# A change to a kernel

A Trainium2 kernel in raw Bass for eight cores. Each change is traced through the code before it is run; then its result is given, and at the end why.

## The inputs

The reference program's inputs, by name, type and shape, before any split over the cores:

~~~text
L0_attn_hidden_states: float32 [16, 2048, 1024]
L0_attn_Wq: float32 [1024, 1024]
L0_attn_bq: float32 [1024]
L0_attn_Wk: float32 [1024, 1024]
L0_attn_bk: float32 [1024]
L0_attn_Wv: float32 [1024, 1024]
L0_attn_bv: float32 [1024]
L0_attn_Wo: float32 [1024, 1024]
L0_attn_bo: float32 [1024]
L0_attn_rel_k: float32 [41, 64]
L0_attn_rel_v: float32 [41, 64]
L0_ffn_rhs: float32 [1024, 1024]
L1_attn_Wq: float32 [256, 1024]
L1_attn_Wk: float32 [256, 1024]
L1_attn_Wv: float32 [1024, 1024]
L1_attn_Wo: float32 [1024, 1024]
L1_attn_gamma: float32 [16]
L1_attn_beta: float32 [16]
L1_ffn_w_gate: float32 [4096, 1024]
L1_ffn_w_up: float32 [4096, 1024]
L1_ffn_w_down: float32 [1024, 4096]
~~~

## The kernel

This version passes the check below. Parts that the changes do not touch are left out, as marked.

~~~python
import numpy as np
import ml_dtypes
from contextlib import ExitStack
import concourse.bass as bass
import concourse.mybir as mybir
from concourse.bass_utils import run_bass_kernel_spmd
F32 = mybir.dt.float32
BF16 = mybir.dt.bfloat16
F8 = mybir.dt.float8e4
ALU = mybir.AluOpType
AT = mybir.ActivationFunctionType
AX = mybir.AxisListType
# ... lines 13 to 22 left out
WCH = 2048
WITEM = [(n, o) for n in ("wg", "wu", "wd") for o in range(0, 8 * INNER, WCH)]
MAGIC = 12582912.0
# ... lines 26 to 35 left out
    def sem(self, name):
        if name not in self.named:
            self.named[name] = self.nc.alloc_semaphore(name=name)
        return self.named[name]
# ... lines 40 to 100 left out
def constants(pr):
# ... lines 102 to 120 left out
    keep("sws", [128, 4], F32)
# ... lines 122 to 124 left out
    with ExitStack() as ps:
# ... lines 126 to 132 left out
        with nc.Block() as blk:
            def pool_prog(g):
# ... lines 135 to 140 left out
                g.memset(t["cst"][:, 1:2], MAGIC)
# ... lines 142 to 165 left out
            def dve_prog(v):
                v.wait_ge(c_zero, 1)
                v.wait_ge(c_ld, 16 * 16)
                v.tensor_scalar(t["rkd"][:], relk[:], relk[:, 0:1], None, ALU.subtract)
                v.tensor_scalar(t["bk0"][:], bk[:], relk[:, 0:1], None, ALU.add)
                v.tensor_scalar(t["bk40"][:], bk[:], relk[:, 40:41], None, ALU.add)
                v.tensor_tensor(t["rvd"][:], rvf[:], rv0f[:], ALU.subtract)
                v.tensor_tensor(t["dva"][:, 0:64], rv40b[:], rv0b[:], ALU.subtract)
                v.tensor_tensor(t["dvb"][:, 64:128], rv40b[:], rv0b[:], ALU.subtract).then_inc(c_done, 1)
            blk.vector(dve_prog)
    return t
def phase_qkv(pr, t):
    nc, d = pr.nc, pr.d
    with ExitStack() as ps:
# ... lines 180 to 218 left out
        with nc.Block() as blk:
# ... lines 220 to 228 left out
            def sp_prog(s):
# ... lines 230 to 243 left out
                for G in range(NG):
# ... lines 245 to 248 left out
                    for r in range(4):
                        if 4 * (G + 1) + r + 1 < NTILE:
                            load(4 * (G + 1) + r + 1)
                        for p in (2 * r, 2 * r + 1):
                            n = G * 8 + p
                            cols = slice(qt * 512, (qt + 1) * 512)
                            s.wait_ge(ev_act, 3 * n + 1)
                            s.dma_start(out=d["h_q"].ap()[sq, p, :, cols], in_=qst[n % 2][:]).then_inc(q_st[n % 2], 16)
                            s.wait_ge(ev_act, 3 * n + 2)
                            s.dma_start(out=d["h_k0"].ap()[sq, p, :, cols], in_=k0st[n % 2][:]).then_inc(k0_st[n % 2], 16)
                            s.wait_ge(ev_act, 3 * n + 3)
                            s.dma_start(out=d["h_k40"].ap()[sq, p, :, cols], in_=k40st[n % 2][:]).then_inc(k40_st[n % 2], 16)
# ... lines 261 to 366 left out
            def dve_prog(v):
# ... lines 368 to 373 left out
                def norm(g):
                    c = slice(g, g + 1)
# ... lines 376 to 378 left out
                    v.tensor_scalar(nmr[:, c], mv[:, 2 * g:2 * g + 1], -1.0, rstd[:, c],
                                    ALU.mult, ALU.mult).then_inc(rstd_ok, 1)
                    v.tensor_scalar(xn[:], xt[g % 3][:], mv[:, 2 * g:2 * g + 1], rstd[:, c], ALU.subtract, ALU.mult)
# ... lines 382 to 384 left out
                    v.tensor_scalar(t["ls0"][:, c], amax[:, c], 1e-12, 1.0 / 127.0, ALU.max, ALU.mult)
# ... lines 386 to 388 left out
                    v.tensor_scalar(xs[:], xn[:], rq[:, c], MAGIC, ALU.mult, ALU.add)
# ... lines 390 to 392 left out
                    v.tensor_scalar(xqb[g % 2][:], xs[:], MAGIC, None, ALU.subtract).then_inc(xqb_ok, 1)
                v.wait_ge(v_ld, 50)
                v.tensor_tensor(vrow40[:], vrow0[:], rvu[:], ALU.add)
                v.drain()
                v.tensor_tensor(vrow0[:], vrow0[:], rvt[:], ALU.add)
                v.drain()
                stats(0)
                for g in range(4):
                    stats(g + 1)
                    norm(g)
                for G in range(NG):
                    for r in range(4):
                        g = 4 * (G + 1) + r
                        if g < NTILE:
                            if g + 1 < NTILE:
                                stats(g + 1)
                            norm(g)
                        m = 4 * G + r
                        if m >= 2:
                            v.wait_ge(v0_st[m % 2], 16 * (m // 2))
                            v.wait_ge(v40_st[m % 2], 16 * (m // 2))
                        for hf in range(2):
                            v.wait_ge(v_ok, 2 * m + hf + 1)
                            for dst, row, last in ((v0st, vrow0, False), (v40st, vrow40, True)):
                                ins = v.tensor_tensor(
                                    AP(dst[m % 2], hf * 4 * 192, [[NPAIR * 192, 128], [192, 4], [128, 2], [1, 64]]),
                                    pv[hf][:].rearrange("p (a b c) -> p a b c", b=2, c=64),
                                    row[:, hf * 512:(hf + 1) * 512].rearrange("p (a b c) -> p a b c", b=2, c=64), ALU.add)
                            ins.then_inc(v_ev, 1)
            blk.vector(dve_prog)
NU = 64
def window(qt, ci):
    lo = max(qt * 512, ci * 128 - 32)
    hi = min(qt * 512 + 512, ci * 128 + 160)
    return (lo, hi) if lo < hi else None
def mask_window(qt, ci):
    lo = max(qt * 512, ci * 128 - 32)
    hi = min(qt * 512 + 512, ci * 128 + 128)
    return (lo, hi) if lo < hi else None
def phase_attn(pr, t):
    nc, d = pr.nc, pr.d
    NP = NSEQ * NPAIR
    N = NP * NU
    UN = [(qt, ci) for qt in range(4) for ci in range(NT)]
    WIN = [window(qt, ci) for qt, ci in UN]
    MSK = [mask_window(qt, ci) for qt, ci in UN]
    nwin = np.cumsum([w is not None for w in WIN])
    nmsk = np.cumsum([m is not None for m in MSK])
    wins = lambda u: int(nwin[-1]) * (u // NU) + int(nwin[u % NU])
    msks = lambda u: int(nmsk[-1]) * (u // NU) + int(nmsk[u % NU])
    NA = 4
    REL_AT, FLIP_AT, BAND_AT = (8, 9, 11, 12), (26, 28), (50, 52, 54, 56)
    EV_AT, INV_AT, FAR_AT = 2, 23, 14
    FILL_AT = [k for k in range(31, 39) for _ in range(2)] + [k for k in range(45, 53) for _ in range(2)]
    with ExitStack() as ps:
        qq = [pr.sbuf(ps, f"b_q{i}", [128, T], BF16) for i in range(2)]
        k0 = [pr.sbuf(ps, f"b_k0{i}", [128, T], BF16) for i in range(2)]
        k40 = [pr.sbuf(ps, f"b_k40{i}", [128, T], BF16) for i in range(2)]
        v0 = [pr.sbuf(ps, f"b_v0{i}", [128, NT * 192], BF16) for i in range(2)]
        v40 = [pr.sbuf(ps, f"b_v40{i}", [128, NT * 192], BF16) for i in range(2)]
        tt = [[pr.sbuf(ps, f"b_t{i}{h}", [128, NT * TBLK], BF16) for h in range(2)] for i in range(2)]
        rsb = pr.sbuf(ps, "b_rsb", [128, 2 * NT * TBLK], BF16)
        ex = [pr.sbuf(ps, f"b_ex{i}", [128, 1024], BF16) for i in range(NA)]
        am = [pr.sbuf(ps, f"b_am{i}", [128, 2 * 160], BF16) for i in range(3)]
        strip = [pr.sbuf(ps, f"b_strip{i}", [128, NT * 2 * 192], BF16) for i in range(2)]
        ab = pr.sbuf(ps, "b_ab", [128, NT * 2 * MR], BF16)
        abt = pr.sbuf(ps, "b_abt", [2 * MR, T], BF16)
        abs_ = pr.sbuf(ps, "b_abs", [2 * MR, T], BF16)
        ea = [pr.sbuf(ps, f"b_ea{i}", [128, T], F32) for i in range(2)]
        eb = [pr.sbuf(ps, f"b_eb{i}", [128, T], F32) for i in range(2)]
        zc = pr.sbuf(ps, "b_zc", [128, 32], F32)
        zr = pr.sbuf(ps, "b_zr", [128, 32], F32)
        rz = pr.sbuf(ps, "b_rz", [128, T], F32)
        of = [pr.sbuf(ps, f"b_of{i}", [128, 512], F32) for i in range(2)]
        ob = pr.sbuf(ps, "b_ob", [128, T], BF16)
        sc = [pr.psum(ps, f"b_sc{i}", [128, 1024]) for i in range(2)]
        oo = [pr.psum(ps, f"b_oo{i}", [128, 512]) for i in range(4)]
        relb, flipb, bandb = oo[2:4], [b[:].bitcast(BF16) for b in oo[0:2]], oo[0:2]
        NW = len(WITEM)
        wf = [pr.sbuf(ps, f"b_wf{i}", [128, WCH], F32) for i in range(2)]
        wc = pr.sbuf(ps, "b_wc", [128, WCH], BF16)
        w8 = [pr.sbuf(ps, f"b_w8{i}", [128, WCH], F8) for i in range(2)]
# ... lines 475 to 486 stand in the diff
        mk_ok, wn_ok, ev_ok = pr.sem("b_mk_ok"), pr.sem("b_wn_ok"), pr.sem("b_ev_ok")
        r_ok, r_ev, t_wr, t_ld, tf_ok = (pr.sem("b_r_ok"), pr.sem("b_r_ev"), pr.sem("b_t_wr"),
                                         pr.sem("b_t_ld"), pr.sem("b_tf_ok"))
        s_wr, a_ld, at_ok, at_ev = pr.sem("b_s_wr"), pr.sem("b_a_ld"), pr.sem("b_at_ok"), pr.sem("b_at_ev")
        at_wr, at_ld = pr.sem("b_at_wr"), pr.sem("b_at_ld")
        z_wr, z_ld, zr_ok, zr_wr, rz_ld = (pr.sem("b_z_wr"), pr.sem("b_z_ld"), pr.sem("b_zr_ok"),
                                           pr.sem("b_zr_wr"), pr.sem("b_rz_ld"))
        bd_ok, fin_ok, o_st = pr.sem("b_bd_ok"), pr.sem("b_fin_ok"), pr.sem("b_o_st")
        with nc.Block() as blk:
            def pool_prog(g):
                g.memset(ones[:], 1.0)
                g.memset(strip[0][:], 0.0)
                g.memset(strip[1][:], 0.0).then_inc(z_ok, 1)
                for n in ("wo", "wqk2", "wv2", "wo2"):
                    g.dma_start(out=d["h_" + n].ap(), in_=d[n].ap()).then_inc(cast_ok, 16)
                def fetch(n):
                    if n >= 2 * NW:
                        return
                    nm, o = WITEM[n % NW]
                    g.dma_start(out=wf[n % 2][:], in_=d[nm].ap()[:, o:o + WCH]).then_inc(wf_ld[n % 2], 16)
                def turn(n):
                    if n < NW:
                        g.wait_ge(ws_ok, n + 1)
# ... lines 510 to 524 stand in the diff
                    for v in range(NU):
                        if P >= 8 and v in CLIP_AT:
                            clip(6 * (P - 8) + CLIP_AT.index(v) // 2, CLIP_AT.index(v) % 2)
                        if v in FREE_AT[P // 8]:
                            turn(6 * P + FREE_AT[P // 8].index(v))
                        if WIN[v] is None:
                            continue
                        u = P * NU + v
                        qt, ci = UN[v]
                        lo, hi = WIN[v]
                        o = lo - (ci * 128 - 32)
                        g.wait_ge(ex_ok, u + 1)
                        if P >= 2:
                            g.wait_ge(s_wr, 16 * 4 * (P - 1))
                        g.tensor_copy(
                            AP(strip[P % 2], ci * 384 + o, [[NT * 384, 128], [192, 2], [1, hi - lo]]),
                            AP(ex[u % NA], lo - qt * 512, [[1024, 128], [512, 2], [1, hi - lo]])).then_inc(wn_ok, 1)
                g.wait_ge(cast_ok, 64)
                for i in range(2):
                    g.wait_ge(w8_st[i], 16 * NW // 2)
            blk.gpsimd(pool_prog)
            def sp_prog(s):
                def load_q(P):
                    i, sq, p = P % 2, P // NPAIR, P % NPAIR
                    if P >= 2:
                        s.wait_ge(qk_ok, NU * (P - 1))
                    s.dma_start(out=qq[i][:], in_=d["h_q"].ap()[sq, p]).then_inc(q_ld[i], 16)
                def load(P):
                    i, sq, p = P % 2, P // NPAIR, P % NPAIR
                    if P >= 2:
                        s.wait_ge(av_ok, NU * (P - 1))
                    s.dma_start(out=k0[i][:], in_=d["h_k0"].ap()[sq, p]).then_inc(qk_ld[i], 16)
                    s.dma_start(out=k40[i][:], in_=d["h_k40"].ap()[sq, p]).then_inc(qk_ld[i], 16)
                    s.dma_start(out=v0[i][:], in_=d["h_v0"].ap()[sq, p]).then_inc(v_ld[i], 16)
                    s.dma_start(out=v40[i][:], in_=d["h_v40"].ap()[sq, p]).then_inc(v_ld[i], 16)
                def skew_out(P):
                    i = P % 2
                    s.wait_ge(r_ev, 4 * (P + 1))
                    for h in range(2):
                        s.dma_start(out=AP(d["h_t"].ap().tensor, (i * 2 + h) * 128 * TROW + 12,
                                           [[TROW + 1, 128], [1, NT * TBLK]]),
                                    in_=rsb[:, h * NT * TBLK:(h + 1) * NT * TBLK]).then_inc(t_wr, 16)
                def skew_in(P):
                    i = P % 2
                    s.wait_ge(t_wr, 32 * (P + 1))
                    if P >= 2:
                        s.wait_ge(qk_ok, NU * (P - 1))
                    for h in range(2):
                        s.dma_start(out=tt[i][h][:], in_=d["h_t"].ap()[i, h, :, 0:NT * TBLK]).then_inc(t_ld, 16)
                def strips(P, qt):
                    a, b = max(4 * qt - 1, 0), (NT if qt == 3 else 4 * qt + 3)
                    s.wait_ge(wn_ok, wins(P * NU + qt * 16 + 15))
                    s.dma_start(out=d["h_strip"].ap()[P % 2, :, a * 384:b * 384],
                                in_=strip[P % 2][:, a * 384:b * 384]).then_inc(s_wr, 16)
                def sums(P):
                    i = P % 2
                    s.wait_ge(ev_ok, 8 * (P + 1))
                    s.dma_start(out=d["h_z"].ap()[P, 0:1, :], in_=ea[i][64:65, :]).then_inc(z_wr, 16)
                    s.dma_start(out=d["h_z"].ap()[P, 1:2, :], in_=eb[i][0:1, :]).then_inc(z_wr, 16)
                def diag(P):
                    s.wait_ge(s_wr, 16 * 4 * (P + 1))
                    if P >= 1:
                        s.wait_ge(at_ok, 2 * P)
                    for h in range(2):
                        s.dma_start(out=AP(ab, h * MR, [[NT * 2 * MR, 128], [2 * MR, NT], [1, MR]]),
                                    in_=AP(d["h_strip"].ap().tensor, (P % 2) * 128 * NT * 384 + h * 192 + 12,
                                           [[NT * 384 + 1, 128], [384, NT], [1, MR]])).then_inc(a_ld, 16)
                def sums_in(P):
                    s.wait_ge(z_wr, 32 * (P + 1))
                    if P >= 1:
                        s.wait_ge(zr_ok, P)
                    s.dma_start(out=zc[:].rearrange("p (a b) -> p a b", b=16),
                                in_=AP(d["h_z"].ap().tensor, P * 2 * T, [[16, 128], [T, 2], [1, 16]])).then_inc(z_ld, 16)
                def inverse(P):
                    s.wait_ge(zr_ok, P + 1)
                    s.dma_start(out=AP(d["h_rz"].ap().tensor, P * 2 * T, [[16, 128], [T, 2], [1, 16]]),
                                in_=zr[:].rearrange("p (a b) -> p a b", b=16)).then_inc(zr_wr, 16)
                    s.wait_ge(zr_wr, 16 * (P + 1))
                    if P >= 1:
                        s.wait_ge(fin_ok, 4 * P)
                    for h in range(2):
                        s.dma_start(out=rz[64 * h:64 * h + 64, :],
                                    in_=AP(d["h_rz"].ap().tensor, (P * 2 + h) * T, [[0, 64], [1, T]])).then_inc(rz_ld, 16)
                def shift_out(P):
                    s.wait_ge(at_ev, 2 * (P + 1))
                    s.dma_start(out=d["h_ab"].ap()[P % 2, :, 64:64 + T], in_=abt[:]).then_inc(at_wr, 16)
# ... lines 611 to 659 left out
            def pe_prog(pe):
                def scores(u):
# ... lines 662 to 671 left out
                    kc = slice(ci * 128, ci * 128 + 128)
                    split = min(max(ci * 128 - q0, 0), 512)
                    first = True
                    for tab, a, b in ((k40[i], 0, split), (k0[i], split, 512)):
                        if a < b:
                            for h in range(2):
                                hr = slice(64 * h, 64 * h + 64)
# ... lines 679 to 682 left out
                    for h in range(2):
                        s_ = sc[u % 2][:, h * 512:(h + 1) * 512]
                        tb = tt[i][h]
                        for b in (ci, ci + 1, ci - 1):
# ... lines 687 to 693 left out
                            elif b == ci + 1:
# ... lines 695 to 734 left out
                def rel(P, n):
                    i, h, half = P % 2, n // 2, n % 2
                    hr = slice(64 * h, 64 * h + 64)
# ... lines 738 to 745 left out
                    for j in range(8):
                        b = half * 8 + j
# ... lines 748 to 771 left out
                for u in range(N + NU):
# ... lines 773 to 777 left out
                    if P == 8 and v == 6:
                        pe.wait_ge(z_ok, 1)
                        pe.wait_ge(ws_ok, NW)
                        pe.wait_ge(ev_ok, 8 * P)
                        pe.matmul(relb[1][:, 0:NW], ones[:], wacc[:], start=True, stop=True).then_inc(tot_ok, 1)
                    if P + 1 < NP and v in REL_AT:
                        rel(P + 1, REL_AT.index(v))
                    if P >= 1 and v in FLIP_AT:
                        flip(P - 1, FLIP_AT.index(v))
                    if P >= 1 and v in BAND_AT:
                        band(P - 1, BAND_AT.index(v))
            blk.tensor(pe_prog)
            def act_prog(a):
                for u in range(N):
                    a.wait_ge(qk_ok, u + 1)
                    if u >= NA:
                        a.wait_ge(av_ok, u - NA + 1)
                        if wins(u - NA) >= 1:
                            a.wait_ge(wn_ok, wins(u - NA))
                    a.activation(ex[u % NA][:], sc[u % 2][:], AT.Exp, scale=0.125).then_inc(ex_ok, 1)
            blk.scalar(act_prog)
            def dve_prog(v):
                def rel(P, n):
                    v.wait_ge(r_ok, 4 * P + n + 1)
                    if n == 0 and P >= 1:
                        v.wait_ge(t_wr, 32 * P)
                    v.tensor_copy(AP(rsb, n * 8 * TBLK, [[2 * NT * TBLK, 128], [TBLK, 8], [1, NREL]]),
                                  AP(relb[n % 2], 0, [[512, 128], [NREL, 8], [1, NREL]])).then_inc(r_ev, 1)
                def fill(P, n):
                    h, b = n // NT, n % NT
                    if n == 0:
                        v.wait_ge(t_ld, 32 * (P + 1))
                    o = b * TBLK + 32
                    tb = tt[P % 2][h]
                    v.scalar_tensor_tensor(tb[:, o:o + 160], t["tmask"][:], rsc[P % 2][:, n:n + 1], tb[:, o:o + 160],
                                           ALU.mult, ALU.add).then_inc(tf_ok, 1)
                def far(P):
                    v.wait_ge(r_ev, 4 * (P + 1))
                    v.tensor_copy(rsc[P % 2][:], AP(rsb, 40, [[2 * NT * TBLK, 128], [TBLK, 2 * NT]]))
                    v.drain()
                def flip(P, n):
                    v.wait_ge(at_ok, 2 * P + n + 1)
                    if n == 0 and P >= 1:
                        v.wait_ge(at_wr, 16 * P)
                    v.tensor_copy(abt[:, n * 1024:(n + 1) * 1024], flipb[n][0:2 * MR, :]).then_inc(at_ev, 1)
                def inverse(P):
                    v.wait_ge(z_ld, 16 * (P + 1))
                    if P >= 1:
                        v.wait_ge(zr_wr, 16 * P)
                    v.reciprocal(zr[:], zc[:]).then_inc(zr_ok, 1)
                def finish(P, qt):
                    i = P % 2
                    cols = slice(qt * 512, (qt + 1) * 512)
                    v.wait_ge(bd_ok, 4 * P + qt + 1)
                    if qt == 0:
                        v.wait_ge(rz_ld, 32 * (P + 1))
                        if P >= 1:
                            v.wait_ge(o_st, 16 * P)
                    v.tensor_tensor(of[qt % 2][0:64, :], bandb[qt % 2][0:64, :], ea[i][0:64, cols], ALU.add)
                    v.tensor_tensor(of[qt % 2][64:128, :], bandb[qt % 2][64:128, :], eb[i][64:128, cols], ALU.add)
                    v.drain()
                    v.tensor_tensor(ob[:, cols], of[qt % 2][:], rz[:, cols], ALU.mult).then_inc(fin_ok, 1)
                def evac(tile):
                    P, qt = tile // 4, tile % 4
                    cols = slice(qt * 512, (qt + 1) * 512)
                    v.wait_ge(av_ok, 16 * (tile + 1))
                    v.tensor_copy(ea[P % 2][:, cols], oo[2 * (tile % 2)][:]).then_inc(ev_ok, 1)
                    v.tensor_copy(eb[P % 2][:, cols], oo[2 * (tile % 2) + 1][:]).then_inc(ev_ok, 1)
                def magnitude(n):
                    v.wait_ge(wf_ld[n % 2], 16 * (n // 2 + 1))
                    v.tensor_reduce(wacc[:, n:n + 1], wf[n % 2][:], AX.X, ALU.add, apply_absolute_value=True).then_inc(ws_ok, 1)
                def scales():
                    v.wait_ge(tot_ok, 1)
                    v.tensor_reduce(t["swm"][:, 0:3], relb[1][:, 0:NW].rearrange("p (a b) -> p a b", a=3), AX.X, ALU.add)
                    v.drain()
                    v.tensor_scalar(t["swm"][:, 0:3], t["swm"][:, 0:3], 1.0 / (D * INNER), 1e-5, ALU.mult, ALU.max)
                    v.drain()
                    v.reciprocal(t["sws"][:, 0:3], t["swm"][:, 0:3]).then_inc(tot_ev, 1)
                    v.drain()
                def ternary(m, step):
# ... lines 858 to 869 stand in the diff
                    m = msks(u)
                    o = lo - (ci * 128 - 32)
                    v.wait_ge(ex_ok, u + 1)
                    if m > 3:
                        v.wait_ge(av_ok, mask_units[m - 4] + 1)
                    v.tensor_tensor(AP(am[(m - 1) % 3], 0, [[320, 128], [160, 2], [1, hi - lo]]),
                                    AP(ex[u % NA], lo - qt * 512, [[1024, 128], [512, 2], [1, hi - lo]]),
                                    AP(t["amask"], o, [[160, 128], [0, 2], [1, hi - lo]]), ALU.mult).then_inc(mk_ok, 1)
                v.memset(rsb[:], 0.0)
                v.drain()
                for n in range(4):
                    rel(0, n)
                far(0)
                for n in range(32):
                    fill(0, n)
                for u in range(N + NU):
                    P, k = u // NU, u % NU
                    if u < N and MSK[k] is not None:
                        mask(u)
                    if u % 16 == EV_AT and 16 <= u <= N + EV_AT:
                        evac(u // 16 - 1)
                    if P < 8 and k in SUM_AT:
                        magnitude(6 * P + SUM_AT.index(k))
                    if P == 8 and k == 6:
                        scales()
                    if 8 <= P < NP and k in TERN_AT:
                        ternary(6 * (P - 8) + TERN_AT.index(k) // 2, TERN_AT.index(k) % 2)
                    if P + 1 < NP:
                        if k in REL_AT:
                            rel(P + 1, REL_AT.index(k))
                        if k == FAR_AT:
                            far(P + 1)
                        for n in range(32):
                            if FILL_AT[n] == k:
                                fill(P + 1, n)
                    if P >= 1:
                        if k == INV_AT:
                            inverse(P - 1)
                        if k in FLIP_AT:
                            flip(P - 1, FLIP_AT.index(k))
                        if k in BAND_AT:
                            finish(P - 1, BAND_AT.index(k))
            rsc = [pr.sbuf(ps, f"b_rsc{i}", [128, 2 * NT], F32) for i in range(2)]
            mask_units = [u for u in range(N) if MSK[u % NU] is not None]
            blk.vector(dve_prog)
def phase_gate(pr, t):
    nc, d = pr.nc, pr.d
    with ExitStack() as ps:
        wo = pr.sbuf(ps, "c_wo", [128, NK * D], BF16)
        rq = pr.sbuf(ps, "c_rq", [128, NK * D], BF16)
        rst = pr.sbuf(ps, "c_rst", [128, NK * D], F32)
        rsw = pr.sbuf(ps, "c_rsw", [128, NK * D], F32)
        rcol = pr.sbuf(ps, "c_rcol", [128, NK], F32)
        rmul = pr.sbuf(ps, "c_rmul", [128, D], F32)
        rinv = pr.sbuf(ps, "c_rinv", [128, D], F32)
        bo = pr.sbuf(ps, "c_bo", [128, D], F32)
        oT = [pr.sbuf(ps, f"c_oT{i}", [128, NK * 512], BF16) for i in range(2)]
        xqT = [pr.sbuf(ps, f"c_xqT{i}", [128, NK * 512], BF16) for i in range(2)]
        xt = [pr.sbuf(ps, f"c_x{i}", [128, D], F32) for i in range(3)]
        sb = [pr.sbuf(ps, f"c_s{i}", [128, D], F32) for i in range(2)]
        gm = [pr.sbuf(ps, f"c_gm{i}", [128, D], F32) for i in range(2)]
        x1 = [pr.sbuf(ps, f"c_x1{i}", [128, D], F32) for i in range(2)]
        pS = [pr.psum(ps, f"c_ps{i}", [128, D]) for i in range(2)]
        pG = [pr.psum(ps, f"c_pg{i}", [128, D]) for i in range(2)]
        r_ld, r_wr, r_bc, r_max, r_q = (pr.sem("c_rld"), pr.sem("c_rwr"), pr.sem("c_rbc"), pr.sem("c_rmax"),
                                        pr.sem("c_rq"))
        w_ld, b_ld = pr.sem("c_wld"), pr.sem("c_bld")
        g_ld, x_ld, x_st = pr.sems("c_gld", 2), pr.sems("c_xld", 3), pr.sems("c_xst", 2)
        s_ok, g_ok, s_ev, g_ev, a_ok, x_ok = (pr.sem("c_s_ok"), pr.sem("c_g_ok"), pr.sem("c_s_ev"),
                                              pr.sem("c_g_ev"), pr.sem("c_a_ok"), pr.sem("c_x_ok"))
        NG = NTILE // 4
        with nc.Block() as blk:
            def pool_prog(g):
                g.dma_start(out=wo[:], in_=d["h_wo"].ap()).then_inc(w_ld, 16)
            blk.gpsimd(pool_prog)
            def sp_prog(s):
                def group(G):
                    i, sq, qt = G % 2, G // 4, G % 4
                    if G >= 2:
                        s.wait_ge(g_ok, 4 * (G - 1))
                    s.dma_start(out=xqT[i][:].rearrange("p (k c) -> p k c", c=512),
                                in_=d["h_xq0"].ap()[sq, :, :, qt * 512:(qt + 1) * 512]).then_inc(g_ld[i], 16)
                    s.dma_start(out=oT[i][:].rearrange("p (k c) -> p k c", c=512),
                                in_=AP(d["h_o"].ap().tensor, sq * NPAIR * 128 * T + qt * 512,
                                       [[T, 128], [128 * T, NPAIR], [1, 512]])).then_inc(g_ld[i], 16)
                def tile(g):
                    if g >= 3:
                        s.wait_ge(x_ok, g - 2)
                    s.dma_start(out=xt[g % 3][:],
                                in_=d["x"].ap()[g // NT, (g % NT) * 128:(g % NT + 1) * 128, :]).then_inc(x_ld[g % 3], 16)
                s.dma_start(out=rst[:], in_=d["rhst"].ap()).then_inc(r_ld, 16)
                s.dma_start(out=rsw[:], in_=d["rhsw"].ap()).then_inc(b_ld, 16)
                s.dma_start(out=bo[:], in_=AP(d["bo"].ap().tensor, 0, [[0, 128], [1, D]])).then_inc(b_ld, 16)
                group(0)
                group(1)
                for g in range(3):
                    tile(g)
                s.wait_ge(r_max, 1)
                s.dma_start(out=AP(d["h_rs"].ap().tensor, 0, [[1, 128], [128, NK], [1, 1]]),
                            in_=AP(rcol, 0, [[NK, 128], [1, NK], [1, 1]]), allow_slow_non_contiguous=True).then_inc(r_wr, 16)
                s.wait_ge(r_wr, 16)
                s.dma_start(out=rmul[:], in_=AP(d["h_rs"].ap().tensor, 0, [[0, 128], [1, D]])).then_inc(r_bc, 16)
                for g in range(NTILE):
                    s.wait_ge(x_ok, g + 1)
                    s.dma_start(out=d["h_x1"].ap()[g // NT, (g % NT) * 128:(g % NT + 1) * 128, :],
                                in_=x1[g % 2][:]).then_inc(x_st[g % 2], 16)
                    if g + 3 < NTILE:
                        tile(g + 3)
                    if g % 4 == 3 and g // 4 + 2 < NG:
                        group(g // 4 + 2)
# ... lines 980 to 1014 left out
            def dve_prog(v):
# ... lines 1016 to 1019 left out
                v.tensor_scalar(rcol[:], rcol[:], 1e-12, 1.0 / 127.0, ALU.max, ALU.mult).then_inc(r_max, 1)
# ... lines 1021 to 1024 left out
                for k in range(NK):
                    v.tensor_tensor(sb[k % 2][:], rsw[:, k * D:(k + 1) * D], rinv[:], ALU.mult)
                    v.drain()
                    ins = v.tensor_scalar(rq[:, k * D:(k + 1) * D], sb[k % 2][:], MAGIC, MAGIC, ALU.add, ALU.subtract)
                ins.then_inc(r_q, 1)
                v.drain()
                def update(g):
# ... lines 1032 to 1035 left out
                    v.tensor_tensor(x1[g % 2][:], sb[g % 2][:], gm[g % 2][:], ALU.mult)
                    v.drain()
                    v.tensor_tensor(x1[g % 2][:], x1[g % 2][:], xt[g % 3][:], ALU.add).then_inc(x_ok, 1)
                for g in range(NTILE):
                    v.wait_ge(s_ok, g + 1)
                    v.tensor_tensor(sb[g % 2][:], pS[g % 2][:], bo[:], ALU.add).then_inc(s_ev, 1)
                    v.wait_ge(g_ok, g + 1)
                    v.tensor_tensor(gm[g % 2][:], pG[g % 2][:], rmul[:], ALU.mult).then_inc(g_ev, 1)
# ... lines 1044 to 1056 left out
def lin_project(pr, t, sq, uT, v1, one_ok):
# ... lines 1058 to 1060 left out
    with ExitStack() as ps:
# ... lines 1062 to 1101 left out
        with nc.Block() as blk:
            def pool_prog(g_):
# ... lines 1104 to 1107 left out
                for g in range(g0, gend):
                    k = k_of(g)
                    g_.wait_ge(un_ok, k + 1)
                    g_.tensor_tensor(ug[:].rearrange("p (a b) -> p a b", b=16),
                                     un[g % 2][:].rearrange("p (a b) -> p a b", b=16), gam, ALU.mult)
# ... lines 1113 to 1117 left out
                    g_.tensor_tensor(AP(ub[g % 2], 0, [[D, 128], [32, 32], [16, 2], [1, 16]]),
                                     AP(ug, 0, [[512, 128], [16, 32], [0, 2], [1, 16]]), bet, ALU.add).then_inc(ub_ok, 1)
# ... lines 1120 to 1268 left out
            def dve_prog(v):
# ... lines 1270 to 1275 left out
                def norm(g):
# ... lines 1277 to 1279 left out
                    v.tensor_scalar(col(NMR, g), mean(g), -1.0, col(RSTD, g), ALU.mult, ALU.mult).then_inc(rstd_ok, 1)
                    v.tensor_scalar(xn[:], xt[g % 4][:], mean(g), col(RSTD, g), ALU.subtract, ALU.mult)
# ... lines 1282 to 1285 left out
                    v.tensor_scalar(ls, col(AMAX, g), 1e-5, 1.0 / 127.0, ALU.max, ALU.mult)
# ... lines 1287 to 1289 left out
                    v.tensor_scalar(xs[:], xn[:], col(RQ, g), MAGIC, ALU.mult, ALU.add)
# ... lines 1291 to 1293 left out
                    v.tensor_scalar(xqb[g % 2][:], xs[:], MAGIC, None, ALU.subtract).then_inc(xqb_ok, 1)
# ... lines 1295 to 1299 left out
                for g in range(g0, gend):
                    k = k_of(g)
                    v.wait_ge(pj_ok, k + 1)
                    v.tensor_reduce(m32[g % 2][:], pqk[g % 2][:].rearrange("p (a b) -> p a b", b=16), AX.X, ALU.add)
                    v.drain()
                    v.tensor_scalar(m32[g % 2][:], m32[g % 2][:], 1.0 / 16.0, None, ALU.mult)
                    v.drain()
                    v.tensor_tensor(uc[g % 2][:].rearrange("p (a b) -> p a b", b=16),
                                    pqk[g % 2][:].rearrange("p (a b) -> p a b", b=16),
                                    AP(m32[g % 2], 0, [[32, 128], [1, 32], [0, 16]]), ALU.subtract).then_inc(uc_ok, 1)
# ... lines 1310 to 1314 left out
                    v.tensor_reduce(v32[g % 2][:], us[:].rearrange("p (a b) -> p a b", b=16), AX.X, ALU.add).then_inc(v_ok, 1)
# ... lines 1316 to 1322 left out
                    v.tensor_tensor(un[g % 2][:].rearrange("p (a b) -> p a b", b=16),
                                    uc[g % 2][:].rearrange("p (a b) -> p a b", b=16),
                                    AP(r32[g % 2], 0, [[32, 128], [1, 32], [0, 16]]), ALU.mult).then_inc(un_ok, 1)
                    v.drain()
            blk.vector(dve_prog)
def lin_attend(pr, t, sq, uT, v1):
# ... lines 1329 to 1335 left out
    with ExitStack() as ps:
        A = [pr.sbuf(ps, f"f_a{i}_{sq}", [128, 2048], BF16) for i in range(3)]
# ... lines 1338 to 1363 left out
        def key_features(e, tl, sem):
# ... lines 1365 to 1368 left out
            e.tensor_tensor(AP(k_, 0, [[KF, 128], [128, 16], [16, 8], [1, 16]]),
                            AP(u_, 0, [[512, 128], [32, 16], [0, 8], [1, 16]]),
                            AP(u_, 0, [[512, 128], [32, 16], [1, 8], [1, 16]]), ALU.mult)
            e.tensor_tensor(AP(k_, 2048, [[KF, 128], [16, 16], [1, 16]]),
                            AP(u_, 0, [[512, 128], [32, 16], [1, 16]]),
                            AP(u_, 8, [[512, 128], [32, 16], [1, 16]]), ALU.mult).then_inc(sem, 1)
        with nc.Block() as blk:
            def pool_prog(g):
                for tl in range(2, 12, 3):
                    key_features(g, tl, kf_p)
                for n, (qt, gr) in enumerate(GRP):
# ... lines 1380 to 1383 left out
                    for h0, r0 in ((0, 0), (1, 64)):
                        ins = g.tensor_tensor(
                            AP(o1, r0 * NK * T + 2 * gr * T + qt * 512, [[NK * T, 64], [T, 2], [1, 512]]),
                            AP(e4[n % 3], r0 * 2048 + h0 * 512, [[2048, 64], [1024, 2], [1, 512]]),
                            AP(rz[n % 2], r0 * 1024, [[1024, 64], [512, 2], [1, 512]]), ALU.mult)
                    ins.then_inc(fin_ok, 1)
            blk.gpsimd(pool_prog)
            def sp_prog(s):
# ... lines 1392 to 1395 left out
                def queries(n):
# ... lines 1397 to 1404 left out
                    for r in range(4):
                        c = slice(r * 512, (r + 1) * 512)
# ... lines 1407 to 1456 left out
            def pe_prog(pe):
# ... lines 1458 to 1479 left out
                def scores(n, ci, hb):
# ... lines 1481 to 1485 left out
                    elif hb == 0:
                        pe.wait_ge(Sa_ok, 3 * (sq + 1))
                        pe.wait_ge(Sd_ok, 3 * (sq + 1))
                    for r in (2 * hb, 2 * hb + 1):
                        rows = slice(32 * r, 32 * r + 32)
# ... lines 1491 to 1551 left out
            def act_prog(a):
# ... lines 1553 to 1560 left out
                for i in range(NS):
                    n, ci = i // 4, i % 4
                    j = ci * 128
                    for hb, ok, av, sem in ((0, qa_ok, ava_ok, sa_ok), (1, qb_ok, avb_ok, sb_ok)):
# ... lines 1565 to 1567 left out
                        cols = slice(hb * 1024, (hb + 1) * 1024)
                        a.activation(A[i % 3][:, cols].rearrange("p (r c) -> p r c", c=512)[:, :, j:512],
                                     sc[:, cols].rearrange("p (r c) -> p r c", c=512)[:, :, j:512],
# ... lines 1571 to 1581 left out
            def dve_prog(v):
                def inverse(n):
                    b = b0 + n
                    v.wait_ge(z_ld, 16 * (b + 1))
                    v.tensor_scalar(zc[n % 2][:], zc[n % 2][:], 6.4e-9, None, ALU.add)
# ... lines 1587 to 1595 left out
                def state(c):
                    v.wait_ge(kd_ok, 12 * sq + 4 * c + 4)
                    v.tensor_scalar(S[c][:, 1024:2048], sc[:, 1024:2048], t["fsc"][:, 0:1], None, ALU.mult)
                    for r in range(4):
                        rows = slice(32 * r, 32 * r + 16)
                        ins = v.tensor_scalar(S8[c][rows, :], oo[rows, 0:512], 4.0, None, ALU.mult)
                    ins.then_inc(Sd_ok, 1)
                def query_features(n):
# ... lines 1604 to 1606 left out
                    v.tensor_tensor(left[m % 2], left[m % 2], right[m % 2], ALU.mult)
                    v.tensor_tensor(q8[m % 2][0:112, :], q8[m % 2][0:112, :], uT[0:112, g * T + qt * 512:g * T + (qt + 1) * 512],
                                    ALU.mult).then_inc(qf_ok, 1)
# ... lines 1610 to 1615 left out
                for i in range(NS):
                    n, ci = i // 4, i % 4
                    j = ci * 128
                    for hb, done, sem in ((0, sa_ok, ma_ok), (1, sb_ok, mb_ok)):
                        half = A[i % 3][:, hb * 1024:(hb + 1) * 1024].rearrange("p (r c) -> p r c", c=512)[:, :, j:j + 128]
                        v.wait_ge(done, s0 + i + 1)
                        v.tensor_tensor(half, half, tri, ALU.mult).then_inc(sem, 1)
# ... lines 1623 to 1631 left out
def phase_ffn(pr, t):
# ... lines 1633 to 1635 left out
    with ExitStack() as ps:
# ... lines 1637 to 1665 left out
        with nc.Block() as blk:
            def sp_prog(s):
# ... lines 1668 to 1672 left out
                def tile(g):
                    rows = slice((g % NT) * 128, (g % NT + 1) * 128)
# ... lines 1675 to 1777 left out
            def dve_prog(v):
# ... lines 1779 to 1783 left out
                def close(g):
# ... lines 1785 to 1788 left out
                    v.tensor_tensor(ot[g % 2][:], g1[:], s1[g % 2][:], ALU.mult)
                    v.drain()
                    v.tensor_tensor(ot[g % 2][:], ot[g % 2][:], x1[g % 2][:], ALU.add).then_inc(ot_ok, 1)
                v.tensor_scalar(sga[:], t["ls1"][:], t["swm"][:, 0:1], None, ALU.mult)
                v.tensor_scalar(sua[:], t["ls1"][:], t["swm"][:, 1:2], None, ALU.mult).then_inc(sc_ok, 1)
                v.drain()
                for g in range(NTILE):
                    c1 = slice(g, g + 1)
                    for c in range(NC_):
# ... lines 1798 to 1802 left out
                        v.tensor_tensor(gu[:, c * 512:(c + 1) * 512], pgu[(2 * n + 1) % 4][:], sg[n % 3][:],
                                        ALU.mult).then_inc(gu_ok, 1)
# ... lines 1805 to 1809 left out
                    v.tensor_tensor(am2[:, c1], am2[:, c1], sua[:, c1], ALU.mult)
                    v.drain()
                    v.tensor_scalar(ds[:, c1], am2[:, c1], 1e-5, 1.0 / 127.0, ALU.max, ALU.mult)
# ... lines 1813 to 1815 left out
                    v.tensor_tensor(qs[:, c1], hs[:, c1], sua[:, c1], ALU.mult).then_inc(qs_ok, 1)
                    v.tensor_scalar(ds[:, c1], ds[:, c1], t["swm"][:, 2:3], None, ALU.mult)
# ... lines 1818 to 1820 left out
                    v.tensor_scalar(hq[g % 2][:], gu[:], MAGIC, None, ALU.subtract).then_inc(hq_ok, 1)
# ... lines 1822 to 1830 left out
    pr = Prog(nc, st)
# ... lines 1832 to 1882 left out
~~~

## The check

Each version is built for the chip and then run in the instruction-level simulator with its race detector on. The run must end, and the outputs must be finite and agree with the reference within bounds. A version can fail by a data race, a semaphore race, a deadlock, NaN or inf, wrong values, a read of memory that it has not written, or a refusal by the build. The simulator fills memory that was never written with NaN and refuses most reads of bytes that still belong to an earlier tile.

## Change 1, to the kernel above

~~~diff
--- before.py
+++ after.py
@@ -475,12 +475,12 @@
         wacc = pr.sbuf(ps, "b_wacc", [128, NW], F32)
         ones = pr.sbuf(ps, "b_ones", [128, 128], F32)
         wf_ld, w8_st, w8_ok = pr.sems("b_wfld", 2), pr.sems("b_w8st", 2), pr.sem("b_w8_ok")
-        wc_ok = pr.sem("b_wc_ok")
+        wt_ok, wc_ok = pr.sem("b_wt_ok"), pr.sem("b_wc_ok")
         ws_ok, tot_ok, tot_ev = pr.sem("b_ws_ok"), pr.sem("b_tot_ok"), pr.sem("b_tot_ev")
         SUM_AT = (5, 7, 13, 15, 17, 29)
-        TERN_AT = (7, 8, 10, 13, 14, 16, 17, 25, 26, 29, 30, 33)
-        CLIP_AT = (9, 10, 14, 15, 17, 18, 26, 27, 30, 31, 34, 35)
-        FREE_AT = (8, 10, 16, 18, 20, 32), (10, 15, 18, 27, 31, 35)
+        TERN_AT = (7, 13, 8, 16, 14, 25, 17, 29, 26, 33, 30, 37)
+        CLIP_AT = (8, 10, 13, 14, 15, 17, 18, 26, 27, 30, 31, 34)
+        FREE_AT = (8, 10, 16, 18, 20, 32), (15, 18, 27, 31, 35, 45)
         z_ok, cast_ok = pr.sem("b_zero"), pr.sem("b_cast")
         q_ld, qk_ld, v_ld = pr.sems("b_qld", 2), pr.sems("b_qkld", 2), pr.sems("b_vld", 2)
         qk_ok, ex_ok, av_ok = pr.sem("b_qk_ok"), pr.sem("b_ex_ok"), pr.sem("b_av_ok")
@@ -510,15 +510,15 @@
                     else:
                         m = n - NW
                         nm, o = WITEM[m]
-                        g.wait_ge(w8_ok, 2 * m + 2)
+                        g.wait_ge(w8_ok, m + 1)
                         g.dma_start(out=d[f"h_{nm}8"].ap()[:, o:o + WCH], in_=w8[m % 2][:]).then_inc(w8_st[m % 2], 16)
                     fetch(n + 2)
                 def clip(m, half):
                     cols = slice(half * WCH // 2, (half + 1) * WCH // 2)
-                    g.wait_ge(wc_ok, m + 1)
-                    if m >= 2:
-                        g.wait_ge(w8_st[m % 2], 16 * (m // 2))
-                    g.tensor_scalar(w8[m % 2][:, cols], wc[:, cols], -1.0, None, ALU.max, saturate=False).then_inc(w8_ok, 1)
+                    g.wait_ge(wt_ok, m + 1)
+                    if m >= 1:
+                        g.wait_ge(w8_ok, m)
+                    g.tensor_scalar(wc[:, cols], wf[m % 2][:, cols], MAGIC, 1.0, ALU.subtract, ALU.min).then_inc(wc_ok, 1)
                 fetch(0)
                 fetch(1)
                 for P in range(NP):
@@ -858,12 +858,12 @@
                     n, j = NW + m, m // (NW // 3)
                     if step == 0:
                         v.wait_ge(wf_ld[n % 2], 16 * (n // 2 + 1))
-                        v.tensor_scalar(wf[n % 2][:], wf[n % 2][:], t["sws"][:, j:j + 1], MAGIC, ALU.mult, ALU.add)
+                        v.tensor_scalar(wf[n % 2][:], wf[n % 2][:], t["sws"][:, j:j + 1], MAGIC, ALU.mult, ALU.add).then_inc(wt_ok, 1)
                     else:
-                        v.drain()
-                        if m >= 1:
-                            v.wait_ge(w8_ok, 2 * m)
-                        v.tensor_scalar(wc[:], wf[n % 2][:], MAGIC, 1.0, ALU.subtract, ALU.min).then_inc(wc_ok, 1)
+                        v.wait_ge(wc_ok, 2 * m + 2)
+                        if m >= 2:
+                            v.wait_ge(w8_st[m % 2], 16 * (m // 2))
+                        v.tensor_scalar(w8[m % 2][:], wc[:], -1.0, None, ALU.max, saturate=False).then_inc(w8_ok, 1)
                 def mask(u):
                     qt, ci = UN[u % NU]
                     lo, hi = MSK[u % NU]
~~~

### Trace

1. Hunks in order.
- Semaphores and schedule tuples: `wt_ok` is added beside `wc_ok`. `TERN_AT`, `CLIP_AT` and `FREE_AT[1]` get new slots; `FREE_AT[0]` and `SUM_AT` stay.
- `turn`: the store of `w8[m % 2]` waits `w8_ok` for m + 1 instead of 2m + 2.
- `clip` (Pool): now waits `wt_ok`, and `w8_ok` when m >= 1. It reads a half of `wf[m % 2]`, writes a half of `wc`, and increments `wc_ok`.
- `ternary` (DVE): step 0 now increments `wt_ok`. Step 1 waits `wc_ok` 2m + 2 and `w8_st`, reads `wc`, writes all of `w8[m % 2]` and increments `w8_ok`.

2. Sizes. `magnitude(6 * P + ...)` runs for P = 0..7, so it covers n = 0..47, and PE waits `ws_ok, NW` at P == 8. So NW = 48, and n = 48 + m has the parity of m. `wf[m % 2]` in `clip` is therefore the buffer `wf[n % 2]` that step 0 wrote. The name agrees with its writer.

3. Operands. `clip` is a Pool `tensor_scalar` from F32 SBUF to BF16 SBUF with two immediates. Step 1 is a DVE `tensor_scalar` from BF16 SBUF to F8 SBUF. Neither touches PSUM, so the GpSimd ban on PSUM is not met. The two operations have merely changed engine. The only growth is one semaphore.

4. Slots decoded from the tuples, index // 2 giving m and index % 2 the step or half, at P = 8.
- DVE step 0: m0 at 7, m1 at 8, m2 at 14, m3 at 17, m4 at 26, m5 at 30.
- DVE step 1: m0 at 13, m1 at 16, m2 at 25, m3 at 29, m4 at 33, m5 at 37.
- Pool clip halves: m0 at 8 and 10, m1 at 13 and 14, m2 at 15 and 17, m3 at 18 and 26, m4 at 27 and 30, m5 at 31 and 34.
- Pool turns, from `FREE_AT[1]`: n48 at 15, n49 at 18, n50 at 27, n51 at 31, n52 at 35, n53 at 45.
No slot repeats inside a tuple, so `.index` finds each one.

5. Does `wc` have its hazards covered? `clip(1, 0)` overwrites what step 1 of m0 read. The line `g.wait_ge(w8_ok, m)` with m = 1 asks for one increment, which step 1 of m0 makes on completion. Reads after writes are held by `v.wait_ge(wc_ok, 2 * m + 2)`: both halves of m0 give 2, both of m1 give 4. Covered.

6. Does `wf` have its hazards covered? Step 0 writes in place and `clip` reads after `wt_ok` m + 1. The refill in `turn` comes after `w8_ok` m + 1, which implies that step 1 of m ran, which in turn waited for both clips of m. No race here. The dropped `v.drain()` guarded DVE's own read of `wf`, which DVE no longer makes.

7. Does `w8` have its hazards covered? Step 1 of m >= 2 waits `w8_st[m % 2]` for 16 * (m // 2). For m = 2 that is 16, the store of m0. The store reads after `w8_ok` m + 1. DVE is the only producer of `w8_ok`, so the count cannot be met by another increment. Data order is sound where the program advances.

8. Now progress, at P = 8. Pool reaches v = 8: `clip(0, 0)` waits `wt_ok` 1 from DVE at k = 7. That step needs `wf_ld[0]` at 16 * (48 // 2 + 1) = 400, the 25 even fetches 0, 2, ..., 48. `turn(46)` ran in P = 7 and called `fetch(48)`, so they exist. Step 0 of m1 at k = 8 needs `fetch(49)`, issued by `turn(47)` in P = 7. Both step 0s can run.

9. Pool v = 10 does `clip(0, 1)`, bringing `wc_ok` to 2. DVE at k = 13 then runs step 1 of m0 and `w8_ok` becomes 1. Pool at v = 13 needs `wt_ok` 2 and `w8_ok` 1, both available: the windows that ACT needs for unit 13 are those through unit 9, which Pool has passed. Pool v = 14 finishes m1 and `wc_ok` is 4. The chain moves this far.

10. DVE k = 14 is step 0 of m2, with n = 50. Its line is `v.wait_ge(wf_ld[n % 2], 16 * (n // 2 + 1))`: `wf_ld[0]` must reach 16 * 26 = 416. Who issues the 26th even fetch? `fetch(n + 2)` at the end of `turn(48)` gives `fetch(50)`. `turn(48)` stands in Pool's slot v = 15.

11. Pool at v = 15 has both a clip and a turn. The printed loop body tests `if P >= 8 and v in CLIP_AT: clip(...)` first and `if v in FREE_AT[P // 8]: turn(...)` second. `CLIP_AT.index(15)` is 4, so the first call is `clip(2, 0)`. It begins with `g.wait_ge(wt_ok, m + 1)`, that is `wt_ok` >= 3. Only step 0 increments `wt_ok`; m0 and m1 have given 2. The third comes from DVE k = 14.

12. The circle: Pool's `clip(2, 0)` waits for step 0 of m2; that waits for `wf_ld[0]` = 416; that needs `fetch(50)`; that is issued by Pool only after `clip(2, 0)`. Could an earlier call supply the load? `fetch(0)` and `fetch(1)` start the sequence and each `turn(n)` fetches n + 2, so by `turn(47)` the last fetch is 49. `wf_ld[0]` stays at 400. DVE cannot skip: its program is in order and `ternary` at k = 14 precedes everything later. The Trainium skill's GPSIMD and VectorE queues are strict FIFO, so neither engine passes its wait.

13. A second circle was worth testing at the same clip: `w8_ok` >= 2 needs step 1 of m1 at DVE k = 16, one slot ahead of Pool. That alone would be harmless, since unit 16 has no mask and `wc_ok` 4 is already present. But DVE cannot get to k = 16 either, being held at 14. The old tuples put `turn(48)` at v = 10 and the first clip of m2 at v = 17, so this wait did not precede its own supply.

14. Remaining places. m3 has the same shape: its clip at v = 18 precedes `turn(49)` in that slot, which would issue `fetch(51)`; so have m4 at v = 27 and m5 at v = 31. Values, dtypes and the store count `16 * NW // 2` raise nothing further.

15. Weighing. Races were closed by `w8_ok`, `wt_ok`, `wc_ok` and `w8_st`; no value fault was found. The wait at Pool v = 15 in pair 8 can never be met, on every schedule, and it halts DVE as well; ACT and PE then stop for lack of masks and windows. The forecast is a deadlock.

Verdict before the run: it deadlocks (chance of passing: 2 in 100).

### Result

The version deadlocked.

~~~text
DeadlockException: Deadlock detected!
simulate(): machine quiescent with 5 timeline(s) still parked — deadlock:
  Core 0: DVE waits for PL, PL waits for DVE.
  Core 0: DVE is stuck at I-23109 (EventSemaphore, just before kernel.py:861): b_wfld0 (Sem134) is 400 and must be >= 416. PL I-5483 (DMACopy, kernel.py:506) would add 16, but comes 5 instructions after I-5478, where PL is stuck; 22 more instructions would add to it.
  Core 0: PL is stuck at I-5478 (EventSemaphore, just before kernel.py:521): b_wt_ok (Sem139) is 2 and must be >= 3. DVE I-23110 (TensorScalarPtr, kernel.py:861) would add 1, but comes 1 instruction after I-23109, where DVE is stuck; 45 more instructions would add to it.
  Core 0: ACT is stuck at I-19856 (EventSemaphore, just before kernel.py:797): b_qk_ok (Sem152) is 535 and must be >= 536. PE I-12703 (Matmult, kernel.py:698) would add 1, but comes 13 instructions after I-12690, where PE is stuck; 488 more instructions would add to it.
  Core 0: SP is stuck at I-6789 (EventSemaphore, just before kernel.py:600): b_zr_ok (Sem171) is 7 and must be >= 8. DVE I-23135 (Reciprocal, kernel.py:827) would add 1, but comes 26 instructions after I-23109, where DVE is stuck; 8 more instructions would add to it.
  Core 0: PE is stuck at I-12690 (EventSemaphore, just before kernel.py:726): b_mk_ok (Sem155) is 157 and must be >= 158. DVE I-23123 (TensorTensor, kernel.py:875) would add 1, but comes 14 instructions after I-23109, where DVE is stuck; 146 more instructions would add to it.
~~~

## Trying a fix

Step 12 found it: `b_wfld0` 400 against 416, `b_wt_ok` 2 against 3. `TERN_AT` and `CLIP_AT` set it off. Reordering clip and turn alone leaves `clip(3, 0)` at 18, before window 19, awaiting step 1 of m2 at 25, behind masks needing that window. So both tuples are made to follow the handshake.

~~~diff
--- before.py
+++ after.py
@@ -479,6 +479,6 @@
         ws_ok, tot_ok, tot_ev = pr.sem("b_ws_ok"), pr.sem("b_tot_ok"), pr.sem("b_tot_ev")
         SUM_AT = (5, 7, 13, 15, 17, 29)
-        TERN_AT = (7, 13, 8, 16, 14, 25, 17, 29, 26, 33, 30, 37)
-        CLIP_AT = (8, 10, 13, 14, 15, 17, 18, 26, 27, 30, 31, 34)
+        TERN_AT = (7, 13, 8, 16, 17, 25, 26, 29, 30, 33, 34, 37)
+        CLIP_AT = (8, 10, 14, 15, 18, 19, 27, 28, 31, 32, 35, 36)
         FREE_AT = (8, 10, 16, 18, 20, 32), (15, 18, 27, 31, 35, 45)
         z_ok, cast_ok = pr.sem("b_zero"), pr.sem("b_cast")
~~~

Each step 0 now stands in a later slot than the turn that fetches its buffer. Each first clip follows its own step 0 and the previous step 1, each step 1 follows both clips, and each turn follows its step 1. Thus every wait between Pool and DVE points to an earlier slot, across pairs too. The counts and buffers are unchanged. The remaining risk is a race or value fault which the deadlock hid, though steps 5 to 7 argue against one. Chance of passing: 91 in 100.

The patched version passed the check.

The pass confirms that the two respaced tuples cure the deadlock with every wait kept; it was not run on a chip. "`TERN_AT` and `CLIP_AT` set it off" is incomplete: `FREE_AT[1]` moved `turn(48)` from 10 to 15, behind `clip(2, 0)`. The circle at 18 was never run alone. Given up: in each pair, from its third item on, step 0 no longer precedes the previous item's step 1. No other printed place needs mending.

## Why change 1 failed

The deciding rule comes from the code: two in-order programs deadlock when each stands at a wait that only a later line of the other can meet. Before the change `turn(48)` stood at v = 10 and waited for `w8_ok`, which Pool's own clips of m0 raised, with no clip of m2 ahead of it. A chip would hang too: the Trainium skill's page on PSUM makes the VectorE and GPSIMD queues strict FIFO, and nothing else issues that load (not run there).

The trace in hindsight. Steps 10 to 12 decided it, and step 13 gives the older order correctly.

Step 15 is false in part: "ACT and PE then stop for lack of masks and windows". PE waits for a mask, `b_mk_ok` at 157 of 158, but ACT waits for scores, `b_qk_ok` at 535 of 536.

Step 14's circle at v = 18 (`clip(3, 0)` before `turn(49)`) is right by the code but was not reached. In the patched version `turn(49)` stays at 18, step 0 of m3 stands at 26 and its first clip at 27, so the circle is gone. The failing run stopped before step 1 of m1, every store of `w8` and every refill behind `w8_ok`. The pass of the patched version carries steps 5 to 7 through all of these. Step 15's remark on PE rested on left-out lines: PE's wait for `b_mk_ok`, which the message places at line 726, is not printed.

To carry over. When a middle pass moves to the engine whose queue also issues the refills, list that queue slot by slot: no wait on the other engine may precede the refill which that engine needs in order to meet it.
